# A change to a kernel

A Trainium2 kernel in Tile for eight cores. Each change is traced through the code before it is run; then its result is given, and at the end why.

## The inputs

From the reference program:

~~~python
kernel_name = 'mk_xattn_ffn_d2_seqx_r4_66ac8f'
~~~

The reference program's inputs, by name, type and shape, before any split over the cores:

~~~text
x: bfloat16 [2, 1024, 256]
ctx_1024: bfloat16 [2, 64, 256]
L0_xattn_W_q: bfloat16 [256, 256]
L0_xattn_W_k: bfloat16 [256, 256]
L0_xattn_W_v: bfloat16 [256, 256]
L0_xattn_W_fc: bfloat16 [256, 256]
L0_ffn_gate_w: bfloat16 [8, 256]
L0_ffn_experts_gate_up: bfloat16 [8, 704, 256]
L0_ffn_experts_down: bfloat16 [8, 256, 352]
L0_ffn_shared_gate_w: bfloat16 [704, 256]
L0_ffn_shared_up_w: bfloat16 [704, 256]
L0_ffn_shared_down_w: bfloat16 [256, 704]
L0_ffn_shared_expert_gate_w: bfloat16 [1, 256]
L1_xattn_Wq: bfloat16 [256, 256]
L1_xattn_bq: bfloat16 [256]
L1_xattn_Wk: bfloat16 [256, 256]
L1_xattn_bk: bfloat16 [256]
L1_xattn_Wv: bfloat16 [256, 256]
L1_xattn_bv: bfloat16 [256]
L1_xattn_Wo: bfloat16 [256, 256]
L1_xattn_bo: bfloat16 [256]
L1_ffn_Wr: bfloat16 [8, 256]
L1_ffn_A: bfloat16 [8, 64, 256]
L1_ffn_Bw: bfloat16 [8, 256, 64]
~~~

## The kernel

This version passes the check below.

~~~python
from concourse import mybir
import concourse.bass as bass
from concourse.masks import make_identity
from concourse.replica_groups import CoreAddress, get_dma_mask_from_physical, logical_to_physical_core_id
AF = mybir.ActivationFunctionType
OP = mybir.AluOpType
BF = mybir.dt.bfloat16
F32 = mybir.dt.float32
AX = mybir.AxisListType
ET = mybir.EngineType
D = 256
E = 8
NI = 704
LNEXP = "natural_log_exp_and_others"
def input_shard_spec():
    return {
        "x": ("core_a", ("core_b", "hbm"), None),
        "ctx_1024": ("core_a", None, None),
    }
def kernel(tc, ins, outs):
    nc = tc.nc
    with (
        tc.sbuf_pool(name="w", bufs=1) as W,
        tc.sbuf_pool(name="t", bufs=2) as T,
        tc.psum_pool(name="big", bufs=5) as PB,
        tc.psum_pool(name="sm", bufs=2) as PS,
        tc.psum_pool(name="acc", bufs=1) as PA,
        tc.manual_schedule(engines={ET.PE, ET.Activation, ET.DVE, ET.Pool, ET.SP}),
    ):
        Kern(tc, ins, outs, W, T, PB, PS, PA).run()
class Kern:
    def __init__(self, tc, ins, outs, W, T, PB, PS, PA):
        self.tc, self.nc, self.ins, self.out = tc, tc.nc, ins, outs[0]
        self.W, self.T, self.PB, self.PS, self.PA = W, T, PB, PS, PA
    def sm(self, shape, dt=F32):
        return self.PS.tile(shape, dt, name="sm", tag="sm")
    def big(self, shape, dt=F32):
        return self.PB.tile(shape, dt, name="big", tag="b")
    def loads(self):
        nc, W, ins = self.nc, self.W, self.ins
        act, sp, pool, dve = nc.scalar, nc.sync, nc.gpsimd, nc.vector
        self.x0 = [W.tile([128, D], BF, name=f"x0_{t}") for t in range(2)]
        for t in range(2):
            act.dma_start(out=self.x0[t][:], in_=ins["x"][0, 128 * t:128 * t + 128, :])
        act.preload_act_table_set(LNEXP)
        self.ctxT = W.tile([128, 2, 64], BF, name="ctxT")
        sp.dma_start_transpose(out=self.ctxT[:], in_=ins["ctx_1024"][0])
        def wT(name, key):
            t = W.tile([128, 2, 256], BF, name=name)
            sp.dma_start_transpose(out=t[:], in_=ins[key][:, :])
            return t
        self.wk0 = wT("wk0", "L0_xattn_W_k")
        self.wq0 = wT("wq0", "L0_xattn_W_q")
        self.wv0 = wT("wv0", "L0_xattn_W_v")
        self.wo0 = wT("wo0", "L0_xattn_W_fc")
        self.warm = W.tile([128, 512], BF, name="warm")
        dve.memset(self.warm[:], 0.0)
        self.eps = W.tile([128, 1], F32, name="eps")
        dve.memset(self.eps[:], 1e-5)
        self.ident = W.tile([128, 128], BF, name="ident")
        make_identity(nc, self.ident[:])
        self.identf = W.tile([128, 128], F32, name="identf")
        make_identity(nc, self.identf[:])
        bsel = W.tile([128, 8, 2], F32, name="bsel")
        dve.memset(bsel[:], 0.0)
        dve.memset(bsel[0:1, 0:4, 0:1], 1.0)
        dve.memset(bsel[0:1, 4:8, 1:2], 1.0)
        self.e0 = W.tile([128, 2, 128], F32, name="e0")
        dve.tensor_copy(self.e0[:].unsqueeze(1), bsel[:, bass.ds(self.pid, 1), :].unsqueeze(3).broadcast_to([128, 1, 2, 128]))
        hm = W.tile([128, 8], BF, name="hmask")
        pool.memset(hm[:], 0.25)
        pool.affine_select(out=hm[:], in_=hm[:], compare_op=OP.is_ge, fill=0.0, base=0, pattern=[[-16, 8]], channel_multiplier=1)
        pool.affine_select(out=hm[:], in_=hm[:], compare_op=OP.is_ge, fill=0.0, base=15, pattern=[[16, 8]], channel_multiplier=-1)
        self.hm = hm
        self.mask2 = W.tile([128, 2], F32, name="mask2")
        dve.reduce_sum(self.mask2[:], hm[:].rearrange("p (j a) -> p a j", a=2), AX.X)
        self.sel4 = W.tile([128, 4], BF, name="sel4")
        dve.reduce_max(self.sel4[:], hm[:].rearrange("p (j a) -> p j a", a=2), AX.X)
        self.ones4 = W.tile([4, 1], BF, name="ones4")
        dve.memset(self.ones4[:], 1.0)
        self.vbd = []
        for l in range(2):
            vbd = W.tile([128, 8, 34], BF, name=f"vbd{l}")
            pool.memset(vbd[:], 0.0)
            pool.memset(vbd[0:64, :, 32:33], 1.0)
            pool.memset(vbd[64:128, :, 33:34], 1.0)
            self.vbd.append(vbd)
        gw = W.tile([9, 256], BF, name="gw")
        pool.dma_start(out=gw[0:8, :], in_=ins["L0_ffn_gate_w"][:, :])
        pool.dma_start(out=gw[8:9, :], in_=ins["L0_ffn_shared_expert_gate_w"][:, :])
        self.gw = gw
        self.loads1(True)
        self.sele = W.tile([128, 9 * 128], BF, name="sele")
        pool.memset(self.sele[:], 1.0)
        pool.affine_select(out=self.sele[:], in_=self.sele[:], compare_op=OP.is_ge, fill=0.0, base=0, pattern=[[1, 9 * 128]], channel_multiplier=-128)
        pool.affine_select(out=self.sele[:], in_=self.sele[:], compare_op=OP.is_ge, fill=0.0, base=127, pattern=[[-1, 9 * 128]], channel_multiplier=128)
        self.wTt = W.tile([128, 256], BF, name="wTt")
        dve.memset(self.wTt[:], 0.0)
        self.guT = W.tile([128, 2, E * NI], BF, name="guT")
        self.guP = W.tile([128, 2, 2, 4, 128], BF, name="guP")
        self.guQ = W.tile([128, 2, 2, 2, 128], BF, name="guQ")
        self.sgT = W.tile([128, 2, NI], BF, name="sgT")
        self.suT = W.tile([128, 2, NI], BF, name="suT")
        self.edT = [W.tile([128, 2, 512], BF, name=f"edT{i}") for i in range(4)]
        self.edL = W.tile([128, 8, 256], BF, name="edL")
        self.edR = W.tile([128, 2, 256], BF, name="edR")
        self.sdT = W.tile([128, 5, 256], BF, name="sdT")
        self.sdL = W.tile([128, 1, 256], BF, name="sdL")
        gu_flat = ins["L0_ffn_experts_gate_up"].rearrange("e i f -> (e i) f")
        ed_flat = ins["L0_ffn_experts_down"].rearrange("e h i -> (e h) i")
        def gu(e, n):
            sp.dma_start_transpose(out=self.guT[:, :, e * NI:(e + n) * NI], in_=gu_flat[e * NI:(e + n) * NI, :])
        def ed(i):
            sp.dma_start_transpose(out=self.edT[i][:], in_=ed_flat[i * 512:(i + 1) * 512, 0:256])
        def edl(i):
            out = self.edL[:, 4 * i:4 * i + 4].rearrange("p e h -> p (e h)").unsqueeze(1)
            sp.dma_start_transpose(out=out, in_=ed_flat[i * 1024:(i + 1) * 1024, 224:352])
        gu(0, 1), gu(1, 1), gu(2, 2), gu(4, 2), ed(0), gu(6, 2), ed(1), ed(2)
        sp.dma_start_transpose(out=self.sgT[:], in_=ins["L0_ffn_shared_gate_w"][:, :])
        sp.dma_start_transpose(out=self.suT[:], in_=ins["L0_ffn_shared_up_w"][:, :])
        ed(3), edl(0), edl(1)
        sp.dma_start_transpose(out=self.sdT[:], in_=ins["L0_ffn_shared_down_w"][:, 0:640])
        sp.dma_start_transpose(out=self.sdL[:], in_=ins["L0_ffn_shared_down_w"][:, 576:704])
    def loads1(self, first=False):
        nc, W, ins = self.nc, self.W, self.ins
        pool = nc.gpsimd
        def ld(name, shape, src):
            t = W.tile(shape, BF, name=name)
            pool.dma_start(out=t[:], in_=src)
            return t
        def wN(name, key):
            return ld(name, [128, 2, 256], ins[key][:, :].rearrange("(c p) o -> p c o", p=128))
        if first:
            self.wk1 = wN("wk1", "L1_xattn_Wk")
            self.wq1 = wN("wq1", "L1_xattn_Wq")
            self.bq = ld("bq", [128, 2], ins["L1_xattn_bq"][:].rearrange("(c p) -> p c", p=128))
            self.wv1 = wN("wv1", "L1_xattn_Wv")
            self.bv = ld("bv", [128, 256], ins["L1_xattn_bv"][:].partition_broadcast(128))
            return
        self.wo1 = wN("wo1", "L1_xattn_Wo")
        self.bo = ld("bo", [128, 256], ins["L1_xattn_bo"][:].partition_broadcast(128))
        self.wr = ld("wr", [8, 256], ins["L1_ffn_Wr"][:, :])
        self.An = ld("An", [128, 4, 256], ins["L1_ffn_A"].rearrange("(c e) r f -> (e r) c f", e=2))
        self.Bn = W.tile([128, 2, E, 64], BF, name="Bn")
        for c in range(2):
            pool.dma_start(out=self.Bn[:, c], in_=ins["L1_ffn_Bw"].rearrange("e (c p) r -> c p e r", p=128)[c])
        self.every = [W.tile([128, 7, 256], BF, name=f"every{t}") for t in range(2)]
        self.y = [W.tile([128, D], BF, name=f"y{t}") for t in range(2)]
        for t in range(2):
            pool.memset(self.every[t][:], 0.0)
        self.cen = W.tile([128, 2, 256], BF, name="cen")
        pool.memset(self.cen[:], -1.0 / D)
        for c in range(2):
            pool.affine_select(out=self.cen[:, c], in_=self.cen[:, c], compare_op=OP.not_equal, fill=1.0 - 1.0 / D, base=128 * c, pattern=[[-1, 256]], channel_multiplier=1)
    def warmup(self, n):
        p = self.PA.tile([128, 512], F32, name="wrm", tag="acc")
        for _ in range(n):
            self.nc.tensor.matmul(p[:], self.warm[:, 0:128], self.warm[:], start=True, stop=True)
    def ctx_prep(self):
        dve, W = self.nc.vector, self.W
        ctxT = self.ctxT
        cm = W.tile([128, 2], F32, name="cm")
        dve.reduce_sum(cm[:], ctxT[:], AX.X)
        self.ctxc = W.tile([128, 2, 64], BF, name="ctxc")
        dve.scalar_tensor_tensor(self.ctxc[:], cm[:].unsqueeze(2).broadcast_to([128, 2, 64]), -1.0 / 64, ctxT[:], OP.mult, OP.add)
        self.ctxT2 = W.tile([128, 2, 2, 64], BF, name="ctxT2")
        dve.tensor_copy(self.ctxT2[:], ctxT[:].unsqueeze(2).broadcast_to([128, 2, 2, 64]))
    def ctx_k(self, l, wk):
        pe, dve = self.nc.tensor, self.nc.vector
        kp = self.sm([128, 2, 64])
        for c in range(2):
            for f in range(2):
                pe.matmul(kp[:, c], wk[:, f, 128 * c:128 * c + 128], self.ctxc[:, f, :], start=f == 0, stop=f == 1)
        kb = self.W.tile([128, 2, 2, 64], BF, name=f"kb{l}")
        dve.tensor_tensor(
            kb[:],
            kp[:].unsqueeze(2).broadcast_to([128, 2, 2, 64]),
            self.mask2[:].unsqueeze(1).unsqueeze(3).broadcast_to([128, 2, 2, 64]),
            OP.mult,
        )
        return kb
    def ctx_v(self, l, wv, bv):
        pe, dve, act = self.nc.tensor, self.nc.vector, self.nc.scalar
        vbd = self.vbd[l]
        vp = self.sm([128, 256])
        for f in range(2):
            pe.matmul(vp[:], self.ctxT2[:, f].rearrange("p a k -> p (a k)"), wv[:, f, :], start=f == 0, stop=f == 1)
        vv = vp[:].rearrange("p (t d) -> p t d", d=32)
        for a in range(2):
            r, cs = slice(64 * a, 64 * a + 64), slice(16 * a, 16 * a + 16)
            if bv is None:
                dve.tensor_copy(vbd[r, :, cs], vv[r, :, cs])
            else:
                bb = bv[:].rearrange("p (t d) -> p t d", d=32)
                dve.tensor_tensor(vbd[r, :, cs], vv[r, :, cs], bb[r, :, cs], OP.add)
        return vbd
    def ln_dve(self, S, x, again=False):
        dve, T = self.nc.vector, self.T
        S["x"] = x
        st = T.tile([128, 6], F32, name="st")
        if not again:
            S["mv"] = T.tile([128, 2], F32, name="mv")
        dve.bn_stats(st[:], x)
        dve.bn_aggr(S["mv"][:], st[:])
    def ln_act(self, S, again=False):
        act, T = self.nc.scalar, self.T
        ls = T.tile([128, 1], F32, name="ls")
        if not again:
            S["rs"] = T.tile([128, 1], F32, name="rs", bufs=4)
        rs = S["rs"]
        act.activation(ls[:], S["mv"][:, 1:2], AF.Ln, bias=self.eps[:])
        act.activation(rs[:], ls[:], AF.Exp, scale=-0.5)
    def ln_apply(self, S, name):
        xl = S["xl"] = self.T.tile([128, D], BF, name=name)
        self.nc.vector.tensor_scalar(xl[:], S["x"], S["mv"][:, 0:1], S["rs"][:], OP.subtract, OP.mult)
    def transpose2(self, x, name, eng):
        p = self.sm([128, 2, 128], BF)
        for c in range(2):
            self.nc.tensor.transpose(p[:, c], x[:, 128 * c:128 * c + 128], self.ident[:])
        o = self.T.tile([128, 2, 128], BF, name=name)
        eng(o[:], p[:])
        return o
    def at_q(self, S, wq, bq, ps=None):
        pe = self.nc.tensor
        qp = (ps or self.sm)([128, 2, 128])
        for c in range(2):
            for f in range(2):
                pe.matmul(qp[:, c], wq[:, f, 128 * c:128 * c + 128], S["xT"][:, f], start=f == 0, stop=f == 1)
        q = S["q"] = self.T.tile([128, 2, 128], BF, name="q")
        if bq is None:
            self.nc.vector.tensor_copy(q[:], qp[:])
        else:
            self.nc.vector.tensor_tensor(q[:], qp[:], bq[:].unsqueeze(2).broadcast_to([128, 2, 128]), OP.add)
    def at_s(self, S, kb, lo=0, hi=4):
        pe, act = self.nc.tensor, self.nc.scalar
        if lo == 0:
            S["pT"] = self.T.tile([128, 4, 2, 128], BF, name="pT")
        pT = S["pT"]
        for j in range(lo, hi):
            r = slice(32 * j, 32 * j + 32)
            sT = self.big([128, 2, 128])
            for c in range(2):
                pe.matmul(sT[:, c], kb[r, c].rearrange("p a k -> p (a k)"), S["q"][r, c], start=True, stop=True)
            act.activation(pT[:, j], sT[:], AF.Exp)
    def bound_a(self, l, wq, bq):
        pe, dve, W = self.nc.tensor, self.nc.vector, self.W
        gp = self.gp = self.big([128, 2, 128])
        for c in range(2):
            for f in range(2):
                w = wq[:, f, 128 * c:128 * c + 128]
                pe.matmul(gp[:, c], w, w, start=f == 0, stop=f == 1)
        self.bsel = None
        if bq is not None:
            self.bsel = W.tile([128, 2, 4], BF, name=f"bsel{l}")
            dve.tensor_tensor(self.bsel[:], self.sel4[:].unsqueeze(1).broadcast_to([128, 2, 4]), bq[:].unsqueeze(2).broadcast_to([128, 2, 4]), OP.mult)
    def bound_a2(self, l):
        gm = self.gm = self.W.tile([128, 2, 128], BF, name=f"gm{l}")
        self.nc.vector.tensor_tensor(
            gm[:].rearrange("p c (h d) -> p c h d", d=16),
            self.gp[:].rearrange("p c (h d) -> p c h d", d=16),
            self.hm[:].unsqueeze(1).unsqueeze(3).broadcast_to([128, 2, 8, 16]),
            OP.mult,
        )
    def bound_b(self, l, kb):
        vp = self.vp = self.big([128, 2, 128])
        for c in range(2):
            self.nc.tensor.matmul(vp[:, c], self.gm[:, c], kb[:, c].rearrange("p a k -> p (a k)"), start=True, stop=True)
    def bound_b2(self, l, kb):
        self.pr = self.W.tile([128, 2, 128], BF, name=f"pr{l}")
        self.nc.vector.tensor_tensor(self.pr[:], self.vp[:], kb[:].rearrange("p c a k -> p c (a k)"), OP.mult)
    def bound_c(self, l, kb):
        pe = self.nc.tensor
        n = 1 if self.bsel is None else 2
        qd = self.qd = (self.big if l == 0 else self.sm)([4, n, 256])
        pe.matmul(qd[:, 0], self.sel4[:], self.pr[:].rearrange("p c k -> p (c k)"), start=True, stop=True)
        if n == 2:
            for c in range(2):
                pe.matmul(qd[:, 1, 128 * c:128 * c + 128], self.bsel[:, c], kb[:, c].rearrange("p a k -> p (a k)"), start=True, stop=True)
    def bound_c2(self, l):
        dve, W, qd = self.nc.vector, self.W, self.qd
        mx = W.tile([4, 2], F32, name=f"mx{l}")
        dve.reduce_max(mx[:, 0:1], qd[:, 0], AX.X)
        if self.bsel is not None:
            b2 = W.tile([4, 256], F32, name=f"b2{l}")
            self.nc.scalar.activation(b2[:], qd[:, 1], AF.Square)
            dve.reduce_max(mx[:, 1:2], b2[:], AX.X)
            dve.scalar_tensor_tensor(mx[:, 0:1], mx[:, 1:2], 32.0 / 8352.0, mx[:, 0:1], OP.mult, OP.add)
        self.over = W.tile([4, 1], BF, name=f"over{l}")
        dve.tensor_scalar(self.over[:], mx[:, 0:1], 6400.0 / 8352.0, None, OP.is_gt)
    def bound_d(self, l):
        cnt = (self.big if l == 0 else self.sm)([1, 1])
        self.nc.tensor.matmul(cnt[:], self.over[:], self.ones4[:], start=True, stop=True)
        self.fl = self.W.tile([1, 1], mybir.dt.int32, name=f"fl{l}")
        self.nc.vector.tensor_copy(self.fl[:], cnt[:])
    def load_flag(self):
        return self.nc.values_load(self.fl[0:1, 0:1], engines=[ET.PE, ET.Activation, ET.DVE], min_val=0, max_val=4)
    def at_safe(self, S, kb, vbd):
        pe, dve, act, T = self.nc.tensor, self.nc.vector, self.nc.scalar, self.T
        sps = [self.big([128, 2, 128]) for _ in range(2)]
        pp = self.big([128, 2, 128], BF)
        for j in range(4):
            r = slice(32 * j, 32 * j + 32)
            sp_ = sps[j % 2]
            for c in range(2):
                pe.matmul(sp_[:, c], S["q"][r, c], kb[r, c].rearrange("p a k -> p (a k)"), start=True, stop=True)
            heads = sp_[:].rearrange("p c (a k) -> p (c a) k", a=2)
            m = T.tile([128, 4], F32, name="msafe", bufs=1)
            dve.reduce_max(m[:], heads, AX.X)
            d = T.tile([128, 4, 64], F32, name="dsafe", bufs=1)
            dve.tensor_tensor(d[:], heads, m[:].unsqueeze(2).broadcast_to([128, 4, 64]), OP.subtract)
            P = T.tile([128, 2, 128], BF, name="Psafe", bufs=1)
            act.activation(P[:].rearrange("p c k -> p (c k)"), d[:].rearrange("p h k -> p (h k)"), AF.Exp)
            for c in range(2):
                pe.transpose(pp[:, c], P[:, c], self.ident[:])
            dve.tensor_copy(S["pT"][:, j], pp[:])
        o = S["o"]
        self.at_v(S, vbd, o)
    def at_v(self, S, vbd, o=None):
        self.at_v_mm(S, vbd)
        self.at_v_n(S, o)
    def at_v_mm(self, S, vbd):
        pe = self.nc.tensor
        np_ = S["np"] = self.sm([128, 8, 34])
        for j in range(4):
            for c in range(2):
                pe.matmul(np_[:, 4 * c + j], S["pT"][:, j, c], vbd[:, 4 * c + j], start=True, stop=True)
    def at_v_n(self, S, o=None):
        dve, np_ = self.nc.vector, S["np"]
        rc = self.T.tile([128, 8, 2], F32, name="rc")
        dve.reciprocal(rc[:], np_[:, :, 32:34])
        if o is None:
            o = S["o"] = self.T.tile([128, D], BF, name="o")
        dve.tensor_tensor(
            o[:].rearrange("p (t a d) -> p t a d", a=2, d=16),
            np_[:, :, 0:32].rearrange("p t (a d) -> p t a d", d=16),
            rc[:].unsqueeze(3).broadcast_to([128, 8, 2, 16]),
            OP.mult,
        )
    def at_o(self, S, wo, res, name, dt=F32, x=None):
        pe, dve = self.nc.tensor, self.nc.vector
        fp = self.sm([128, D])
        for c in range(2):
            pe.matmul(fp[:], S["oT"][:, c], wo[:, c], start=c == 0, stop=c == 1)
        if x is None:
            x = self.W.tile([128, D], dt, name=name)
        dve.tensor_tensor(x[:], fp[:], res, OP.add)
        return x
    def router_prep(self):
        act, W = self.nc.scalar, self.W
        gs = W.tile([9, 1], F32, name="gs")
        gcp = W.tile([9, 256], BF, name="gcp")
        act.activation(gcp[:], self.gw[:], AF.Copy, scale=-1.0 / D, accum_out=gs[:])
        self.gc = W.tile([9, 256], F32, name="gc")
        act.activation(self.gc[:], self.gw[:], AF.Identity, bias=gs[:])
    def router_prep2(self):
        pe, act, W, gc = self.nc.tensor, self.nc.scalar, self.W, self.gc
        gp = self.big([128, 2, 16])
        for c in range(2):
            pe.transpose(gp[:, c, 0:9], gc[:, 128 * c:128 * c + 128], self.identf[0:9, 0:9])
        self.gT = W.tile([128, 2, 9], F32, name="gT")
        act.copy(self.gT[:], gp[:, :, 0:9])
    def router_t(self, S):
        p = self.sm([128, 2, 128])
        for c in range(2):
            self.nc.tensor.transpose(p[:, c], S["x1"][:, 128 * c:128 * c + 128], self.identf[:])
        S["x1Tp"] = p
    def router_tc(self, S, again=False):
        if not again:
            S["x1T"] = self.T.tile([128, 2, 128], F32, name="x1T")
        self.nc.scalar.copy(S["x1T"][:], S["x1Tp"][:])
    def router_mm(self, S, t):
        for f in range(2):
            self.nc.tensor.matmul(self.lp[:, t, 0:9], S["x1T"][:, f], self.gT[:, f], start=f == 0, stop=f == 1)
    def router_w(self, A, B):
        dve, act, T = self.nc.vector, self.nc.scalar, self.T
        lg = self.lg = T.tile([128, 2, 9], F32, name="lg")
        for t, S in ((0, A), (1, B)):
            dve.tensor_scalar(lg[:, t], self.lp[:, t, 0:9], S["rs"][:], None, OP.mult)
        m8 = T.tile([128, 2, 8], F32, name="m8")
        for t in range(2):
            dve.max(m8[:, t], lg[:, t, 0:8])
        d = T.tile([128, 2, 9], F32, name="dl")
        dve.tensor_copy(d[:, :, 8:9], lg[:, :, 8:9])
        dve.tensor_tensor(d[:, :, 0:8], lg[:, :, 0:8], m8[:, :, 0:1].broadcast_to([128, 2, 8]), OP.subtract)
        th = self.th = T.tile([128, 2, 9], F32, name="th")
        act.activation(th[:], d[:], AF.Tanh, scale=0.5)
        self.msk = T.tile([128, 2, 8], F32, name="msk")
        dve.tensor_tensor(self.msk[:], lg[:, :, 0:8], m8[:, :, 1:2].broadcast_to([128, 2, 8]), OP.is_ge)
    def router_w2(self, step):
        dve, T = self.nc.vector, self.T
        if step == 1:
            dve.tensor_tensor(self.w9[:, :, 0:8], self.e2[:], self.rc[:].unsqueeze(2).broadcast_to([128, 2, 8]), OP.mult)
            return
        th = self.th
        w9 = self.w9 = T.tile([128, 2, 9], BF, name="w9")
        a = T.tile([128, 2, 8], F32, name="ra")
        dve.tensor_scalar(a[:], th[:, :, 0:8], -1.0, 1.0, OP.mult, OP.add)
        dve.tensor_scalar(w9[:, :, 8:9], th[:, :, 8:9], 0.5, 0.5, OP.mult, OP.add)
        r = T.tile([128, 2, 8], F32, name="rr")
        dve.reciprocal(r[:], a[:])
        ex = T.tile([128, 2, 8], F32, name="ex")
        dve.scalar_tensor_tensor(ex[:], th[:, :, 0:8], 1.0, r[:], OP.add, OP.mult)
        sm = T.tile([128, 2], F32, name="smx")
        dve.reduce_sum(sm[:], ex[:], AX.X)
        e2 = T.tile([128, 2, 8], F32, name="e2")
        dve.tensor_tensor(e2[:], ex[:], self.msk[:], OP.mult)
        rc = T.tile([128, 2], F32, name="rcx")
        dve.reciprocal(rc[:], sm[:])
        self.e2, self.rc = e2, rc
    def router_b(self, k):
        pe, act = self.nc.tensor, self.nc.scalar
        if k == -1:
            wp = self.sm([9, 2, 128], BF)
            for t in range(2):
                pe.transpose(wp[:, t], self.w9[:, t], self.ident[:])
            act.copy(self.wTt[0:9], wp[:].rearrange("p t n -> p (t n)"))
            self.wB = self.W.tile([128, 9, 2, 128], BF, name="wB")
            return
        n = 1 if k == 4 else 2
        bp = self.sm([128, 2, 256])
        for j in range(n):
            e = 2 * k + j
            pe.matmul(bp[:, j], self.sele[:, 128 * e:128 * e + 128], self.wTt[:], start=True, stop=True)
        act.copy(self.wB[:, 2 * k:2 * k + n].rearrange("p e t n -> p e (t n)"), bp[:, 0:n])
    def gu(self, S, g):
        self.gu_mm(S, g)
        self.gu_h(S, g)
    def gu_w(self, u, j, f, up):
        if u < 4:
            o = (2 * u + j // 2) * NI + up * 352 + 128 * (j % 2)
            return self.guT[:, f, o:o + 128]
        if u == 4:
            return self.guP[:, f, up, j]
        if u == 5 and j < 2:
            return self.guQ[:, f, up, j]
        o = [0, 128, 256, 384, 512, 576][j - 2 if u == 5 else j + 2]
        return (self.suT if up else self.sgT)[:, f, o:o + 128]
    def gu_rest(self, n, k, eng):
        w = 128 // n
        out = (self.guP if n == 2 else self.guQ)[:, :, :, k].rearrange("p f u (e i) -> p f u e i", i=w)
        src = self.guT[:].rearrange("p f (e u i) -> p f u e i", e=E, u=2)[:, :, :, n * k:n * k + n, 288 if n == 2 else 256:352 if n == 2 else 288]
        eng.tensor_copy(out, src)
    def gu_mm(self, S, u):
        pe, act, T = self.nc.tensor, self.nc.scalar, self.T
        gps, ups = self.big([128, 4, 128]), self.big([128, 4, 128])
        for dst, up in ((gps, 0), (ups, 1)):
            for j in range(4):
                for f in range(2):
                    pe.matmul(dst[:, j], self.gu_w(u, j, f, up), S["x2T"][:, f], start=f == 0, stop=f == 1)
        sg = T.tile([128, 4, 128], BF, name="sg", bufs=4)
        act.activation(sg[:], gps[:], AF.Silu)
        S["gu", u] = sg, ups
    def gu_h(self, S, u):
        sg, ups = S.pop(("gu", u))
        hu = self.T.tile([128, 4, 128], BF, name="hu", bufs=8)
        self.nc.vector.tensor_tensor(hu[:], sg[:], ups[:], OP.mult)
        S["hu", u] = hu
    def hw(self, S, u, eng):
        t, hT = S["t"], S["hT"]
        hu = S.pop(("hu", u))
        if u < 4:
            eng.tensor_tensor(
                hT[:, 4 * u:4 * u + 4].rearrange("p (e j) n -> p e j n", j=2),
                hu[:].rearrange("p (e j) n -> p e j n", j=2),
                self.wB[:, 2 * u:2 * u + 2, t].unsqueeze(2).broadcast_to([128, 2, 2, 128]),
                OP.mult,
            )
        elif u == 4:
            eng.tensor_tensor(hT[:, 16:20], hu[:], self.wX[:, 0:4, t], OP.mult)
        else:
            lo = 0
            if u == 5:
                eng.tensor_tensor(hT[:, 20:22], hu[:, 0:2], self.wX[:, 4:6, t], OP.mult)
                lo = 2
            eng.tensor_tensor(hT[:, 4 * u + lo:4 * u + 4], hu[:, lo:4], self.wB[:, 8:9, t].broadcast_to([128, 4 - lo, 128]), OP.mult)
    def mixed_gates(self, n, eng):
        if n == 2:
            self.wX = self.W.tile([128, 6, 2, 128], BF, name="wX")
        w = 128 // n
        for b in range(n):
            r = slice(w * b, w * b + w)
            eng.tensor_copy(self.wX[r, 0:4] if n == 2 else self.wX[r, 4:6], self.wB[r, b:8:n])
    def ed_quads(self, g, eng):
        for b in (1, 3, 0, 2):
            eng.tensor_copy(self.edR[32 * b:32 * b + 32, g], self.edL[32:64, 4 * g + b])
    def ed_pairs(self, g, eng):
        eng.tensor_copy(self.edL[0:64, 4 * g + 1:4 * g + 4:2], self.edL[64:128, 4 * g:4 * g + 4:2])
    def down(self, S, lo, hi):
        for i in range(lo, hi):
            lh = S["hT"][:, i]
            if i < 16:
                e, j = divmod(i, 2)
                rhs = self.edT[e // 2][:, j, 256 * (e % 2):256 * (e % 2) + 256]
            elif i < 20:
                rhs = self.edL[:, 2 * (i - 16) + 1]
            elif i < 22:
                rhs = self.edR[:, i - 20]
            elif i < 27:
                rhs = self.sdT[:, i - 22]
            else:
                rhs, lh = self.sdL[64:128, 0], S["hT"][64:128, i]
            self.nc.tensor.matmul(S["acc"][:], lh, rhs, start=i == 0, stop=i == 27)
    def l1_prep(self, step):
        pe, dve, act, pool, W = self.nc.tensor, self.nc.vector, self.nc.scalar, self.nc.gpsimd, self.W
        if step == 0:
            self.kb1 = self.ctx_k(1, self.wk1)
            self.ctx_v(1, self.wv1, self.bv)
        elif step in (1, 2):
            if step == 1:
                self.BT = W.tile([128, 4, 256], BF, name="BT")
            bp = self.big([128, 2, 256], BF)
            for c in range(2):
                for j in range(2):
                    e = 4 * (step - 1) + 2 * j
                    pe.transpose(bp[:, j, 128 * c:128 * c + 128], self.Bn[:, c, e:e + 2].rearrange("p e r -> p (e r)"), self.ident[:])
            act.copy(self.BT[:, 2 * step - 2:2 * step], bp[:])
        elif step == 30:
            self.sA = W.tile([128, 4], F32, name="sA")
            self.scr = W.tile([128, 256], BF, name="scr")
            for j in range(2):
                act.activation(self.scr[:], self.An[:, j], AF.Copy, accum_out=self.sA[:, j:j + 1])
        elif step == 31:
            sA, scr = self.sA, self.scr
            for j in range(2, 4):
                act.activation(scr[:], self.An[:, j], AF.Copy, accum_out=sA[:, j:j + 1])
            self.sw = W.tile([8, 1], F32, name="sw")
            act.activation(scr[0:8], self.wr[:], AF.Copy, accum_out=self.sw[:])
        elif step == 32:
            sA, sw = self.sA, self.sw
            self.Ac = W.tile([128, 4, 256], BF, name="Ac")
            nA = W.tile([128, 4], F32, name="nA")
            pool.tensor_scalar(nA[:], sA[:], -1.0 / D, None, OP.mult)
            pool.tensor_tensor(self.Ac[:], self.An[:], nA[:].unsqueeze(2).broadcast_to([128, 4, 256]), OP.add)
            nw = W.tile([8, 1], F32, name="nw")
            pool.tensor_scalar(nw[:], sw[:], -1.0 / D, None, OP.mult)
            self.wrc = W.tile([8, 256], F32, name="wrc")
            pool.tensor_tensor(self.wrc[:], self.wr[:], nw[:].broadcast_to([8, 256]), OP.add)
        elif step == 4:
            rp = self.sm([128, 2, 8])
            for c in range(2):
                pe.transpose(rp[:, c], self.wrc[:, 128 * c:128 * c + 128], self.identf[0:8, 0:8])
            self.wrT = W.tile([128, 2, 8], BF, name="wrT")
            act.copy(self.wrT[:], rp[:])
    def run(self):
        nc, tc, W, T = self.nc, self.tc, self.W, self.T
        pe, dve, act, pool, sp = nc.tensor, nc.vector, nc.scalar, nc.gpsimd, nc.sync
        self.pid = dve.partition_id()
        A, B = {"t": 0}, {"t": 1}
        TT = ((0, A), (1, B))
        self.loads()
        self.warmup(6)
        for t, S in TT:
            self.ln_dve(S, self.x0[t][:])
            self.ln_act(S)
        self.ctx_prep()
        for t, S in TT:
            self.ln_apply(S, "xl")
        A["xT"] = self.transpose2(A["xl"], "xT", act.copy)
        kb0 = self.ctx_k(0, self.wk0)
        B["xT"] = self.transpose2(B["xl"], "xT", act.copy)
        self.bound_a(0, self.wq0, None)
        self.at_q(A, self.wq0, None)
        self.bound_a2(0)
        self.at_q(B, self.wq0, None)
        self.router_prep()
        self.at_s(A, kb0)
        self.ctx_v(0, self.wv0, None)
        self.bound_b(0, kb0)
        self.bound_b2(0, kb0)
        self.at_s(B, kb0)
        self.at_v(A, self.vbd[0])
        self.at_v_mm(B, self.vbd[0])
        self.bound_c(0, kb0)
        self.at_v_n(B)
        self.bound_c2(0)
        A["oT"] = self.transpose2(A["o"], "oT", act.copy)
        self.router_prep2()
        A["x1"] = self.at_o(A, self.wo0, self.x0[0][:], "x1_0")
        self.kb1 = self.ctx_k(1, self.wk1)
        B["oT"] = self.transpose2(B["o"], "oT", act.copy)
        self.bound_d(0)
        self.bound_a(1, self.wq1, self.bq)
        self.bound_a2(1)
        B["x1"] = self.at_o(B, self.wo0, self.x0[1][:], "x1_1")
        flag0 = self.load_flag()
        with tc.If(flag0 != 0):
            for t, S in TT:
                self.at_safe(S, kb0, self.vbd[0])
                S["oT"] = self.transpose2(S["o"], "oT", act.copy)
                self.at_o(S, self.wo0, self.x0[t][:], None, x=S["x1"])
        for t, S in TT:
            self.router_t(S)
            self.ln_dve(S, S["x1"][:])
        self.lp = self.sm([128, 2, 16])
        for t, S in TT:
            self.router_tc(S)
            self.ln_act(S)
        act.preload_act_table_set("silu_and_others")
        self.bound_b(1, self.kb1)
        self.bound_b2(1, self.kb1)
        for t, S in TT:
            self.ln_apply(S, "xl")
        for t, S in TT:
            self.router_mm(S, t)
            S["x2T"] = self.transpose2(S["xl"], f"x2T{t}", dve.tensor_copy)
            S["hT"] = W.tile([128, 28, 128], BF, name=f"hT{t}")
        self.router_w(A, B)
        self.gu_mm(A, 0)
        self.gu_mm(B, 0)
        self.gu_h(A, 0)
        self.router_w2(0)
        self.router_w2(1)
        self.gu_h(B, 0)
        self.gu(A, 1)
        self.router_b(-1)
        self.loads1()
        self.gu_rest(2, 0, pool)
        self.gu_rest(2, 1, pool)
        self.gu_rest(4, 0, pool)
        self.gu_rest(2, 2, pool)
        self.gu_rest(2, 3, pool)
        self.gu_rest(4, 1, pool)
        self.gu(B, 1)
        self.router_b(0)
        self.hw(A, 0, dve)
        A["acc"] = self.PA.tile([128, D], F32, name="accA", tag="acc")
        self.gu(A, 2)
        self.router_b(1)
        self.hw(B, 0, dve)
        self.hw(A, 1, dve)
        self.gu(B, 2)
        self.router_b(2)
        self.router_b(3)
        self.hw(B, 1, pool)
        self.down(A, 0, 4)
        self.gu(A, 3)
        self.router_b(4)
        self.ctx_v(1, self.wv1, self.bv)
        self.hw(A, 2, dve)
        self.down(A, 4, 8)
        self.gu(B, 3)
        self.hw(B, 2, pool)
        self.mixed_gates(2, dve)
        self.mixed_gates(4, pool)
        self.l1_prep(30)
        self.gu(A, 4)
        self.bound_c(1, self.kb1)
        self.hw(A, 3, dve)
        self.bound_c2(1)
        self.down(A, 8, 12)
        self.gu(B, 4)
        self.hw(B, 3, pool)
        self.l1_prep(31)
        self.ed_quads(0, pool)
        self.gu(A, 5)
        self.hw(A, 4, dve)
        self.down(A, 12, 16)
        self.ed_quads(1, pool)
        self.ed_pairs(0, dve)
        self.ed_pairs(1, dve)
        self.gu(B, 5)
        self.bound_d(1)
        self.hw(B, 4, pool)
        self.hw(A, 5, dve)
        self.gu(A, 6)
        self.hw(A, 6, dve)
        self.down(A, 16, 20)
        self.gu(B, 6)
        act.preload_act_table_set(LNEXP)
        self.hw(B, 5, pool)
        self.down(A, 20, 28)
        self.l1_prep(32)
        B["acc"] = self.big([128, D])
        def x2(S):
            x = S["x2"] = T.tile([128, D], F32, name="x2")
            dve.tensor_tensor(x[:], S["acc"][:], S["x1"][:], OP.add)
            xb = S["x2b"] = T.tile([128, D], F32, name="x2b")
            pool.tensor_tensor(xb[:], x[:], self.bo[:], OP.add)
        def weights_T(c):
            p = self.big([128, 4, 128], BF)
            for j in range(4):
                pe.transpose(p[:, j], self.Ac[:, j, 128 * c:128 * c + 128], self.ident[:])
            act.copy(self.AcT[:, c], p[:])
        self.AcT = W.tile([128, 2, 4, 128], BF, name="AcT")
        x2(A)
        self.ln_dve(A, A["x2"][:])
        self.ln_act(A)
        flag1 = self.load_flag()
        self.hw(B, 6, dve)
        self.ln_apply(A, "xl")
        self.down(B, 0, 16)
        A["xT"] = self.transpose2(A["xl"], "xT", act.copy)
        self.down(B, 16, 19)
        self.at_q(A, self.wq1, self.bq)
        self.down(B, 19, 23)
        self.at_s(A, self.kb1)
        self.down(B, 23, 28)
        x2(B)
        self.warmup(1)
        self.ln_dve(B, B["x2"][:])
        self.at_v(A, self.vbd[1])
        self.ln_act(B)
        self.l1_prep(4)
        weights_T(0)
        self.warmup(2)
        with tc.If(flag1 != 0):
            self.at_safe(A, self.kb1, self.vbd[1])
        self.ln_apply(B, "xl")
        A["oT"] = self.transpose2(A["o"], "oT", dve.tensor_copy)
        B["xT"] = self.transpose2(B["xl"], "xT", act.copy)
        A["x3"] = self.at_o(A, self.wo1, A["x2b"][:], "x3_0", BF)
        weights_T(1)
        self.warmup(1)
        self.ln_dve(A, A["x3"][:])
        A["x3T"] = self.transpose2(A["x3"], "x3T0", act.copy)
        self.ln_act(A)
        self.warmup(2)
        lp = self.sm([128, 8])
        for f in range(2):
            pe.matmul(lp[:], A["x3T"][:, f], self.wrT[:, f], start=f == 0, stop=f == 1)
        m8 = T.tile([128, 8], F32, name="m81")
        dve.max(m8[:], lp[:])
        dl = T.tile([128, 8], F32, name="dl1")
        dve.tensor_scalar(dl[:], lp[:], m8[:, 0:1], None, OP.subtract)
        mk = T.tile([128, 8], F32, name="mk1")
        dve.tensor_scalar(mk[:], lp[:], m8[:, 1:2], None, OP.is_ge)
        ex = T.tile([128, 8], F32, name="ex1")
        act.activation(ex[:], dl[:], AF.Exp, scale=A["rs"][:])
        self.l1_prep(1)
        self.at_q(B, self.wq1, self.bq, self.big)
        self.at_s(B, self.kb1)
        G = W.tile([128, 9], F32, name="G")
        Gall = W.tile([128, 8, 9], F32, name="Gall")
        dve.scalar_tensor_tensor(G[:, 0:8], ex[:], 1.0, mk[:], OP.mult, OP.mult, accum_out=G[:, 8:9])
        with tc.collective(replica_groups=[list(range(8))], shared_outs=[Gall[:]], sems=1) as cc:
            (recv,) = cc.sems
            cc.remote_dma_broadcast_einops(Gall[:], G[:], remote_sem=recv, repeat="R p f -> S p R f")
            cc.wait_inc(recv, 16, acquire=[Gall[:]])
        def mid_mm(S):
            p = S["midp"] = self.big([128, 4, 128])
            for j in range(4):
                for f in range(2):
                    pe.matmul(p[:, j], self.AcT[:, f, j], S["x3T"][:, f], start=f == 0, stop=f == 1)
            mid = S["mid"] = W.tile([128, 4, 128], BF, name=f"mid{S['t']}")
            act.copy(mid[:], p[:])
        mid_mm(A)
        self.l1_prep(2)
        self.at_v(B, self.vbd[1])
        self.warmup(3)
        gcol = self.big([128, 9])
        for i in range(2):
            pe.matmul(gcol[:], self.e0[:, i], Gall[:, 4 * i], start=i == 0, stop=i == 1)
        with tc.If(flag1 != 0):
            self.at_safe(B, self.kb1, self.vbd[1])
        B["oT"] = self.transpose2(B["o"], "oT", act.copy)
        self.warmup(1)
        B["x3"] = self.W.tile([128, D], BF, name="x3_1")
        gcs = W.tile([128, 4], F32, name="gcs")
        rg = T.tile([128, 1], F32, name="rg")
        dve.reciprocal(rg[:], gcol[:, 8:9])
        for a in range(2):
            r = slice(64 * a, 64 * a + 64)
            dve.tensor_scalar(gcs[r], gcol[r, a:8:2], rg[r], None, OP.mult)
        gB = W.tile([128, 4, 256], BF, name="gB")
        for j in range(4):
            if j < 3:
                dve.tensor_scalar(gB[:, j], self.BT[:, j], gcs[:, j:j + 1], None, OP.mult)
            else:
                act.mul(gB[:, j], self.BT[:, j], gcs[:, j:j + 1])
        self.at_o(B, self.wo1, B["x2b"][:], None, x=B["x3"])
        every, y = self.every, self.y
        yp = [self.big([128, D]) for t in range(2)]
        def y_mm(S, rhs, first):
            for f in range(2):
                pe.matmul(yp[S["t"]][:], S["x3T"][:, f], rhs[:, f], start=first and f == 0, stop=not first and f == 1)
        def y_out(S):
            dve.scalar_tensor_tensor(y[S["t"]][:], yp[S["t"]][:], S["rs"][:], S["x3"][:], OP.mult, OP.add)
        y_mm(A, self.cen, True)
        self.warmup(1)
        for j in range(4):
            pe.matmul(yp[0][:], A["mid"][:, j], gB[:, j], start=False, stop=j == 3)
        y_out(A)
        weff = W.tile([128, 2, 256], BF, name="weff")
        wp_ = [self.big([128, 256]) for c in range(2)]
        for c in range(2):
            for j in range(4):
                pe.matmul(wp_[c][:], self.Ac[:, j, 128 * c:128 * c + 128], gB[:, j], start=j == 0, stop=j == 3)
            if c == 0:
                B["x3T"] = self.transpose2(B["x3"], "x3T1", act.copy)
        self.ln_dve(B, B["x3"][:])
        act.copy(weff[:, 0], wp_[0][:])
        self.ln_act(B)
        dve.tensor_copy(weff[:, 1], wp_[1][:])
        y_mm(B, self.cen, True)
        y_mm(B, weff, False)
        y_out(B)
        of = self.out[:, :, :].rearrange("b n d -> (b n) d").rearrange("(r t p) d -> p r t d", t=2, p=128)
        with tc.collective(replica_groups=[list(range(8))], shared_outs=[e[:] for e in every], sems=2) as cc:
            for arm in tc.SwitchCoreId([ET.Pool]):
                rank = arm.logical % 8
                base = arm.logical - rank
                node = arm.node_id_4
                phys = [logical_to_physical_core_id(base + r, node) for r in range(8)]
                mask = [get_dma_mask_from_physical(phys[r], phys[0]) for r in range(8)]
                home = CoreAddress.from_physical(phys[0])
                if rank:
                    for t in range(2):
                        cc.remote_dma(
                            every[t][:, rank - 1],
                            y[t][:],
                            remote_sem=cc.sems[t],
                            pid=home.pnc,
                            routing_id=home.rid,
                            dma_engine_mask=mask[rank],
                        )
                else:
                    cc.wait_entry_barrier(synchronizes=[e[:] for e in every])
                    for t in range(2):
                        cc.wait_inc(cc.sems[t], sum(m.bit_count() for m in mask[1:]), acquire=[every[t][:]])
        for t in range(2):
            sp.dma_start(out=of[:, 0, t], in_=y[t][:])
            sp.dma_start(out=of[:, 1:, t], in_=every[t][:])
~~~

## The check

Each version is built for the chip and then run in the instruction-level simulator with its race detector on. The run must end, and the outputs must be finite and agree with the reference within bounds. A version can fail by a data race, a semaphore race, a deadlock, NaN or inf, wrong values, a read of memory that it has not written, or a refusal by the build. The simulator fills memory that was never written with NaN and refuses most reads of bytes that still belong to an earlier tile. Tile gives a tile its slot at its first write; tiles of one tag take their slots in the order in which the code first writes them, while other ready work may be reordered; a deadlock over slots is found when the kernel is built.

## Change 1, to the kernel above

~~~diff
--- before.py
+++ after.py
@@ -279,12 +279,13 @@
     def bound_c2(self, l):
         dve, W, qd = self.nc.vector, self.W, self.qd
         mx = W.tile([4, 2], F32, name=f"mx{l}")
-        dve.reduce_max(mx[:, 0:1], qd[:, 0], AX.X)
-        if self.bsel is not None:
-            b2 = W.tile([4, 256], F32, name=f"b2{l}")
-            self.nc.scalar.activation(b2[:], qd[:, 1], AF.Square)
-            dve.reduce_max(mx[:, 1:2], b2[:], AX.X)
-            dve.scalar_tensor_tensor(mx[:, 0:1], mx[:, 1:2], 32.0 / 8352.0, mx[:, 0:1], OP.mult, OP.add)
+        if self.bsel is None:
+            dve.reduce_max(mx[:, 0:1], qd[:, 0], AX.X)
+        else:
+            b2 = W.tile([4, 1], F32, name=f"b2{l}")
+            dve.tensor_reduce(mx[:], qd[:], AX.X, OP.max, apply_absolute_value=True)
+            dve.tensor_tensor(b2[:], mx[:, 1:2], mx[:, 1:2], OP.mult)
+            dve.scalar_tensor_tensor(mx[:, 0:1], b2[:], 32.0 / 8352.0, mx[:, 0:1], OP.mult, OP.add)
         self.over = W.tile([4, 1], BF, name=f"over{l}")
         dve.tensor_scalar(self.over[:], mx[:, 0:1], 6400.0 / 8352.0, None, OP.is_gt)
     def bound_d(self, l):
@@ -517,12 +518,11 @@
         elif step == 30:
             self.sA = W.tile([128, 4], F32, name="sA")
             self.scr = W.tile([128, 256], BF, name="scr")
-            for j in range(2):
-                act.activation(self.scr[:], self.An[:, j], AF.Copy, accum_out=self.sA[:, j:j + 1])
+        elif 33 <= step < 37:
+            j = step - 33
+            act.activation(self.scr[:], self.An[:, j], AF.Copy, accum_out=self.sA[:, j:j + 1])
         elif step == 31:
-            sA, scr = self.sA, self.scr
-            for j in range(2, 4):
-                act.activation(scr[:], self.An[:, j], AF.Copy, accum_out=sA[:, j:j + 1])
+            scr = self.scr
             self.sw = W.tile([8, 1], F32, name="sw")
             act.activation(scr[0:8], self.wr[:], AF.Copy, accum_out=self.sw[:])
         elif step == 32:
@@ -579,9 +579,8 @@
         self.kb1 = self.ctx_k(1, self.wk1)
         B["oT"] = self.transpose2(B["o"], "oT", act.copy)
         self.bound_d(0)
+        B["x1"] = self.at_o(B, self.wo0, self.x0[1][:], "x1_1")
         self.bound_a(1, self.wq1, self.bq)
-        self.bound_a2(1)
-        B["x1"] = self.at_o(B, self.wo0, self.x0[1][:], "x1_1")
         flag0 = self.load_flag()
         with tc.If(flag0 != 0):
             for t, S in TT:
@@ -591,15 +590,16 @@
         for t, S in TT:
             self.router_t(S)
             self.ln_dve(S, S["x1"][:])
+        self.bound_a2(1)
         self.lp = self.sm([128, 2, 16])
         for t, S in TT:
             self.router_tc(S)
             self.ln_act(S)
         act.preload_act_table_set("silu_and_others")
         self.bound_b(1, self.kb1)
+        self.ln_apply(A, "xl")
         self.bound_b2(1, self.kb1)
-        for t, S in TT:
-            self.ln_apply(S, "xl")
+        self.ln_apply(B, "xl")
         for t, S in TT:
             self.router_mm(S, t)
             S["x2T"] = self.transpose2(S["xl"], f"x2T{t}", dve.tensor_copy)
@@ -633,24 +633,29 @@
         self.router_b(3)
         self.hw(B, 1, pool)
         self.down(A, 0, 4)
+        self.l1_prep(30)
         self.gu(A, 3)
         self.router_b(4)
+        self.bound_c(1, self.kb1)
+        self.l1_prep(33)
+        self.hw(A, 2, dve)
+        self.bound_c2(1)
+        self.down(A, 4, 8)
         self.ctx_v(1, self.wv1, self.bv)
-        self.hw(A, 2, dve)
-        self.down(A, 4, 8)
         self.gu(B, 3)
+        self.l1_prep(34)
         self.hw(B, 2, pool)
         self.mixed_gates(2, dve)
         self.mixed_gates(4, pool)
-        self.l1_prep(30)
+        self.bound_d(1)
         self.gu(A, 4)
-        self.bound_c(1, self.kb1)
+        self.l1_prep(35)
         self.hw(A, 3, dve)
-        self.bound_c2(1)
         self.down(A, 8, 12)
         self.gu(B, 4)
+        self.l1_prep(36)
+        self.l1_prep(31)
         self.hw(B, 3, pool)
-        self.l1_prep(31)
         self.ed_quads(0, pool)
         self.gu(A, 5)
         self.hw(A, 4, dve)
@@ -659,7 +664,6 @@
         self.ed_pairs(0, dve)
         self.ed_pairs(1, dve)
         self.gu(B, 5)
-        self.bound_d(1)
         self.hw(B, 4, pool)
         self.hw(A, 5, dve)
         self.gu(A, 6)
~~~

### Trace

**Step 1. The diff, hunk by hunk.**
- `bound_c2`: for layer 1 one `tensor_reduce` with absolute value reads PSUM tile `qd` [4,2,256] (tag `sm`) into `mx` [4,2]. `b2` shrinks from [4,256] to [4,1], and the ScalarE Square is gone.
- `l1_prep`: step 30 only makes `sA` and `scr`. Steps 33 to 36 each sum one `An[:, j]` into `sA[:, j]`. Step 31 keeps only `sw`.
- `run`, first: `at_o(B)` (tag `sm`) comes before `bound_a(1)` (tag `b`, tile `gp`).
- `run`, second: `bound_a2(1)` moves behind `tc.If(flag0 != 0)`, the two `router_t` and the two `ln_dve`. `ln_apply(A)` precedes `bound_b2(1)`.
- `run`, third: `bound_c(1)`, `bound_c2(1)`, `bound_d(1)`, `ctx_v(1)` and the sum steps change place among the `gu` stages.
- `run`, fourth: the old `bound_d(1)` is removed.

**Step 2. Arithmetic of the new `bound_c2`.** For layer 1, `n` is 2, so `qd` is 4 × 512 fp32, 2048 bytes per partition, one bank. `qd[:, 0]` is written by one matmul of 256 columns, and `qd[:, 1]` by two of 128, so all 512 columns are written before the read. Reducing the innermost axis gives [4,2], the shape of `mx`. The old value was the maximum of squares; the new one is the square of the maximum absolute value, equal up to rounding. The absolute value also applies to `qd[:, 0]`; that is a quadratic form k·G·k per head and not negative apart from rounding. A slightly larger maximum could only raise the flag towards the safe softmax, so no wrong value follows.

**Step 3. Operands of those instructions.** VectorE takes one PSUM input here, which the Trainium skill's PSUM page permits. `mx` is SBUF fp32. `tensor_tensor` reads `mx[:, 1:2]` twice, with the same start partition 0, and writes `b2`. The next instruction reads `b2` and `mx[:, 0:1]`, both also from partition 0, so no quadrant mismatch arises. Whether the builder takes the positional order `AX.X, OP.max` and the keyword is not shown by the printed lines; it resembles `reduce_max(out, in, AX.X)` with an operator added. For layer 0, `bsel` is None, because `bound_a(1)` that sets it still stands after `bound_c2(0)`; only `mx[:, 0:1]` is then written and read.

**Step 4. The sums in `l1_prep`.** Does every column of `sA` get written before step 32? The calls run 30, 33 (j=0), 34 (j=1), 35 (j=2), 36 (j=3), 31, and much later 32. `33 <= step < 37` cannot catch 30, 31, 32 or 4. Step 30 creates `self.scr` and `self.sA` before 33 uses them, and step 31 takes `scr = self.scr` and no longer needs `sA`. `An` and `wr` are loaded by `self.loads1()`, called before `gu(B, 1)`, hence before step 33. The writes to `scr` are on ScalarE alone and nobody reads it. Could ScalarE waiting earlier for `An` close a cycle? The DMA is issued on the Pool queue before `gu_rest`, and the Pool work ahead of it does not depend on step 33. No cycle exists. Copy is in every table set, so no set is lost.

**Step 5. `gp` held across the If.** Tag `b` has 5 slots. `bound_a(1)` takes one, and `bound_a2(1)` reads it after the If. Inside the If, `at_safe(A)` takes two `sps` and one `pp`: 4 in use with `gp`. `at_safe(B)` needs three more. Its first gets the fifth slot; its second needs a slot that A has given back. A's `sps` are last read by `reduce_max` and the subtract for j=2 and 3, and `pp` by the `tensor_copy` of j=3, all before B's code. Would the sixth tile have to take `gp`'s slot by rotation? The allocator takes from a pool of free slots, so any of A's three serves. For A's three slots PE waits only for DVE work earlier in the same block. No instruction in the If needs `bound_a2`. When the If is skipped, `gp` is simply read afterwards.

**Step 6. After the If.** DVE order is `ln_dve(A)`, `ln_dve(B)`, `bound_a2(1)`, `ln_apply(A)`, `bound_b2(1)`, `ln_apply(B)`. PE order is `router_t` for both, `bound_b(1)`, `router_mm`. `bound_b(1)` waits for `gm1`, whose DVE write waits for `gp` and `hm`, both earlier. `ln_apply(A)` waits for `rs` from `ln_act(A)`, and ScalarE needs only `x1Tp` from PE and `mv` from DVE, both earlier. The chain goes forward. `sm` holds the two `x1Tp`, freed by `router_tc`; then `lp` stays in one slot while the transposes use the other, in unchanged order.

**Step 7. Slots of `sm` in the middle.** The new order of first writes is: `bp` of `router_b(4)`, `qd` of `bound_c(1)`, `vp` of `ctx_v(1)`, `cnt` of `bound_d(1)`. With two slots, `vp` needs `bp` or `qd` released; `bp` is released by `act.copy`, which sits before step 33 on ScalarE. `cnt` needs `qd` or `vp` released. `qd` is read by `bound_c2(1)`, which follows `hw(A, 2, dve)` on DVE; that needs `wB` from `router_b(2)` and `hu` of `gu(A, 2)`, all earlier. `lp` was consumed by `router_w`. `down(A, 4, 8)` reads `hT` 4 to 7 from `hw(A, 1)`, earlier too.

**Step 8. Flag and value lifetimes.** `bound_c(1)` reads `self.pr` from `bound_b2(1)`, `self.bsel` from `bound_a(1)`, and `kb1`. `bound_d(1)` reads `over1` from `bound_c2(1)`, now one stage before. `self.fl` becomes `fl1` after `flag0` was loaded and before `flag1 = self.load_flag()`. The write of `vbd[1]` by `ctx_v(1)` precedes `at_v(A, self.vbd[1])`. The DVE copy of `cnt` comes after `mixed_gates(2, dve)`, which needs `wB` through expert 7 from `router_b(3)`. All are written first.

**Step 9. Weighing.** No fault was followed to a failure. The riskiest access is the read of `gp` after an If whose six tiles share its tag; the free-slot allocation with A's `sps` and `pp` released by `dve.tensor_copy(S["pT"][:, j], pp[:])` and the reads before it closes that. The unseen signature of `tensor_reduce` is the remaining doubt. The forecast is that the version passes.

Verdict before the run: it passes the check (chance of passing: 83 in 100).

### Result

The version deadlocked.

~~~text
concourse.bass_interp.DeadlockException: Deadlock detected!
Tile big_421 (needed by I-420, BassTileConditionalBlock from kernel.py::585) is waiting for a slot of tag 'b' of pool 'big' (bufs=5); only 1 of that tag's slots is held (by big_401), but this control-flow block can't start until as many are free as its body uses.
If the tiles on a line above must be live at the same time, raise bufs= for their tag or give some of them another tag.
Core 0, ins I-558, InstMatmult from kernel.py::366 deadlocked waiting for instruction I-488, InstTensorTensor from kernel.py::347 to complete in instruction I-558
Core 0, ins I-558, InstMatmult from kernel.py::366 deadlocked waiting for instruction I-554, InstMatmult from kernel.py::344 to start in instruction I-558
Core 0, ins I-558, InstMatmult from kernel.py::366 deadlocked waiting for instruction I-420, BassTileConditionalBlock from kernel.py::585 to start in instruction I-558
Core 0, ins I-559, InstMatmult from kernel.py::366 deadlocked waiting for instruction I-488, InstTensorTensor from kernel.py::347 to complete in instruction I-559
Core 0, ins I-559, InstMatmult from kernel.py::366 deadlocked waiting for instruction I-554, InstMatmult from kernel.py::344 to start in instruction I-559
Core 0, ins I-559, InstMatmult from kernel.py::366 deadlocked waiting for instruction I-558, InstMatmult from kernel.py::366 to start in instruction I-559
Core 0, ins I-562, InstBNStats from kernel.py::203 deadlocked waiting for instruction I-488, InstTensorTensor from kernel.py::347 to complete in instruction I-562
Core 0, ins I-562, InstBNStats from kernel.py::203 deadlocked waiting for instruction I-420, BassTileConditionalBlock from kernel.py::585 to start in instruction I-562
Core 0, ins I-563, InstBNStatsAggregate from kernel.py::204 deadlocked waiting for instruction I-562, InstBNStats from kernel.py::203 to complete in instruction I-563
Core 0, ins I-565, InstMatmult from kernel.py::366 deadlocked waiting for instruction I-556, 
~~~

## Trying a fix

The conditional block I-420 cannot start: tag `b` has 5 slots, and one is held by big_401. By program order big_401 is likely `gp` of `bound_a(1)`, written before `tc.If(flag0 != 0)`, while its last reader, the DVE multiply of `bound_a2(1)`, now stands behind the block. The body makes 2 × 3 `big` tiles in its two `at_safe` calls, so it evidently wants all 5 slots at entry; 4 are free. The moved `self.bound_a2(1)` set this off. The message is cut at I-565. A repair can keep `gp` from living across the block. Moving `bound_a(1)` behind it as well does so and keeps the new place of `bound_a2(1)`. The last If also has `gcol` live across it, but its body makes only 3, so 4 free slots suffice.

~~~diff
--- before.py
+++ after.py
@@ -581,5 +581,4 @@
         self.bound_d(0)
         B["x1"] = self.at_o(B, self.wo0, self.x0[1][:], "x1_1")
-        self.bound_a(1, self.wq1, self.bq)
         flag0 = self.load_flag()
         with tc.If(flag0 != 0):
@@ -591,4 +590,5 @@
             self.router_t(S)
             self.ln_dve(S, S["x1"][:])
+        self.bound_a(1, self.wq1, self.bq)
         self.bound_a2(1)
         self.lp = self.sm([128, 2, 16])
~~~

No tile of tag `b` is then live at the entry of the first If, so all 5 slots are free. Behind it, `gp` is written by PE after both `router_t` and read by DVE after both `ln_dve`; neither side waits for later work. `self.bsel` is still set before `bound_c(1)`. The risk left is a second fault hidden by the deadlock, in the reordered `sm` tiles or the absolute-value reduction; both look sound. Chance of passing: 88 in 100.

The patched version passed the check.

The run confirms that this patch removes the deadlock and that the `tensor_reduce` call and the moved sum steps pass; it was not run on a chip. The message does not name `gp`, but in the printed code `gp` of `bound_a(1)` is the only tile of tag `b` written ahead of this If and read behind it, so `big_401` is `gp`. The patch cures the fault for the check. Given up is the place of `bound_a(1)` ahead of the If; `bound_a2(1)` keeps its new place.

## Why change 1 failed

The rule that decides the case comes from the message: a control-flow block "can't start until as many are free as its body uses". Reuse of slots inside the body does not make up for one held across it. Before change 1, `bound_a2(1)` read `gp` ahead of the If, so its slot could be freed before the block.

On a chip. The build stops while the instructions are being ordered, so no program exists and nothing reaches a chip.

The trace in hindsight. Step 5 went wrong. It counted the six tiles correctly and asked the right question, but answered "The allocator takes from a pool of free slots, so any of A's three serves". B can reuse what A freed, as the passing kernel with the same If body shows. The false part is that four free slots at entry are enough. "No instruction in the If needs `bound_a2`" misses that the block as a whole needs the slot which `bound_a2(1)` frees.

"When the If is skipped, `gp` is simply read afterwards" does not help, since slots are reserved when the kernel is built, whatever the flag's value. Step 6 listed the DVE order from `ln_dve(A)` onward but left the If out of the chain it called forward. Step 9 did name this access as the riskiest, but its claim that the free-slot allocation "closes that" repeats the error of step 5. Its doubt about the `tensor_reduce` call is answered by the patched version, which keeps the call and passes.

To carry over. When a change leaves a tile that the body does not use live across a `tc.If`, by moving its last use behind the block or its first write ahead of it, count the tiles of that tag first written in the If's body, up to `bufs`, and check that this many slots are free at its entry. Do not rely on reuse inside the body to make up for a slot that is held across it.
